# A change to a kernel

A Trainium2 kernel in raw Bass. Each change is traced through the code before it is run; then its result is given, and at the end why.

## The inputs

From the reference program:

~~~python
kernel_name = 'mk_macaron_d1_jaxref_r4_7e7b45'
_drawn_inputs = setup_inputs
def setup_inputs(seed: int=0):
    np.random.seed(seed)
    _w = jnp.asarray
    def _L0_attn_setup():
        import jax, jax.numpy as jnp
        import numpy as np
        DT = 0.01
        DAMP_MIN = 0.0005
        BATCH, SEQ, D_IN, N_STATE = (16, 512, 256, 128)
        key = jax.random.key(seed)
        k1, k2, k3, k4, k5 = jax.random.split(key, 5)
        u = jax.random.normal(k1, (BATCH, SEQ, D_IN), jnp.float32)
        A_real = jnp.minimum(jax.random.normal(k2, (N_STATE,), jnp.float32) * 0.1 - DAMP_MIN, -DAMP_MIN)
        A_imag = jax.random.normal(k3, (N_STATE,), jnp.float32)
        B = jax.random.normal(k4, (N_STATE, D_IN), jnp.float32) * 0.02
        C = jax.random.normal(k5, (D_IN, N_STATE), jnp.float32) * 0.02
        return {'u': u, 'A_real': A_real, 'A_imag': A_imag, 'B': B, 'C': C}
    _L0_attn_in = _L0_attn_setup()
    def _L0_ffn_setup():
        import jax, jax.numpy as jnp
        import numpy as np
        B, S, D, E, F = (2, 512, 256, 8, 1024)
        key = jax.random.key(seed)
        ks = jax.random.split(key, 4)
        return {'hidden_states': jax.random.normal(ks[0], (B, S, D), dtype=jnp.float32), 'Wr': jax.random.normal(ks[1], (D, E), dtype=jnp.float32) * (1.0 / np.sqrt(D)), 'W1': jax.random.normal(ks[2], (E, D, F), dtype=jnp.float32) * (1.0 / np.sqrt(D)), 'b1': jnp.zeros((E, F), dtype=jnp.float32), 'W2': jax.random.normal(ks[3], (E, F, D), dtype=jnp.float32) * (1.0 / np.sqrt(F)), 'b2': jnp.zeros((E, D), dtype=jnp.float32)}
    _L0_ffn_in = _L0_ffn_setup()
    _d = {'L0_attn_u': _L0_attn_in['u'], 'L0_attn_A_real': _L0_attn_in['A_real'], 'L0_attn_A_imag': _L0_attn_in['A_imag'], 'L0_attn_B': _L0_attn_in['B'], 'L0_attn_C': _L0_attn_in['C'], 'L0_ffn_Wr': _L0_ffn_in['Wr'], 'L0_ffn_W1': _L0_ffn_in['W1'], 'L0_ffn_b1': _L0_ffn_in['b1'], 'L0_ffn_W2': _L0_ffn_in['W2'], 'L0_ffn_b2': _L0_ffn_in['b2']}
    _x0 = _d['L0_attn_u']
    _d['L0_attn_u'] = jax.random.normal(jax.random.fold_in(jax.random.key(seed), 1), (1, 4096, 256), dtype=_x0.dtype)
    del _x0
    return _d
def setup_inputs(seed=0):
    import zlib
    import numpy as np
    out = dict(_drawn_inputs(seed))
    spreads = {'L0_ffn_b1': (0.0, 0.279), 'L0_ffn_b2': (0.0, 0.1)}
    factors = {}
    for name, (base, spread) in spreads.items():
        noise = np.random.default_rng([zlib.crc32(name.encode()), seed]).standard_normal(out[name].shape)
        drawn = base * np.exp(spread * noise) if base else spread * noise
        out[name] = jnp.asarray(drawn.astype(out[name].dtype))
    for name, factor in factors.items():
        out[name] = (out[name] * factor).astype(out[name].dtype)
    return out
~~~

## The kernel

This version passes the check below. Parts that the changes do not touch are left out, as marked.

~~~python
from contextlib import ExitStack
import concourse.bass as bass
from concourse import mybir
F32 = mybir.dt.float32
F16 = mybir.dt.float16
BF16 = mybir.dt.bfloat16
I32 = mybir.dt.int32
U32 = mybir.dt.uint32
U8 = mybir.dt.uint8
ALU = mybir.AluOpType
ACT = mybir.ActivationFunctionType
AX = mybir.AxisListType.X
ABSMAX = bass.bass_isa.ReduceOp.absmax
P = 128
T = 4096
D = 256
DC = D // P
E = 8
F = 1024
FC = F // P
N = 128
NJ = T // P
CH = 512
CT = CH // P
NC = T // CH
NT = NJ + E - 1
NTE = NT + NT % 2
XS = 5
XW = D + 4
MEAN, RSTD, STD, SHIFT = range(D, XW)
YW = D + E + 1
GR = 8
RING = 6
# ... lines 34 to 39 stand in the diff
EXPONENT = 0x7F800000
TINY = 1e-30
WE = DC * F
# ... lines 43 to 48 stand in the diff
    def link(self, instruction):
        instruction.then_inc(self.sem, 1)
        self.n += 1
        self.engine.wait_ge(self.sem, self.n)
def macaron(nc, A):
    u, out = A["L0_attn_u"][0], A["out"][0]
    x1_dram = nc.dram_tensor("x_after_ffn1", [T, XW], F32, kind="Internal").ap()
    rec_dram = {ph: nc.dram_tensor(f"records_{ph}", [T, 4], F32, kind="Internal").ap() for ph in (1, 2)}
    x2_dram = nc.dram_tensor("x_after_ssm", [T, D], F32, kind="Internal").ap()
    ctx = ExitStack()
    with ctx:
        def sb(name, shape, dt=F32):
            return ctx.enter_context(nc.sbuf_tensor(name, shape, dt))
        def sem(name):
            return ctx.enter_context(nc.semaphore(name))
        ARENA = 15872
# ... lines 65 to 80 stand in the diff
        wrc = wr9[:, :, 0:E]
        bt = sb("bt", [P, DC, N])
        ct = sb("ct", [P, YW])
# ... lines 84 to 88 left out
        state = sb("state", [P, 2])
# ... lines 90 to 100 left out
        logits = sb("logits", [P, NJ, E])
        records = sb("records", [P, NJ, 4])
        shift, rstd, halfp = (records[:, :, k] for k in range(3))
        nm2 = sb("nm2", [P, NJ])
        ssq = sb("ssq", [P, NJ])
        ve2 = sb("ve2", [P, NJ])
        rot = sb("rot", [P, 2, 2])
        spin = sb("spin", [P, 2])
# ... lines 109 to 111 left out
        sorti = sb("sorti", [P, NT, 3], I32)
        eid = sb("eid", [P, NT], I32)
        def view(at, *shape, dt=F32):
            size = 1
            for s in shape:
                size *= s
            words = size // 2 if dt in (F16, BF16) else size
            assert at + words <= ARENA
            a = big[:, 2 * E * WB + 4 * at:2 * E * WB + 4 * (at + words)].bitcast(dt)
            names = "abcd"[:len(shape)]
            if len(shape) == 1:
                return a
            return a.rearrange("p (" + " ".join(names) + ") -> p " + " ".join(names),
                               **{n: s for n, s in zip(names, shape)})
        xall = view(0, NC, CT, D)
        xt = [view(8192 + k * DC * CH, DC, CH) for k in range(2)]
        xstat = view(10240, NJ, 6)
        xmv = view(10432, NJ, 2)
        xve = view(10496, NJ)
        xneg = view(10528, NJ)
# ... lines 132 to 141 stand in the diff
        og = [view(6144 + k * XW, XW) for k in range(2)]
        xg = [view(8192 + k * D, D) for k in range(RING)]
        xng = [view(9728 + k * D, D) for k in range(2)]
        xts = [view(10240 + k * 256, 2, DC, P, dt=F16) for k in range(2)]
        xs = [view(k * CT * XW, CT, XW) for k in range(XS)]
        uns = [view(5200 + k * CT * D, CT, D) for k in range(2)]
        uts = [view(7248 + k * DC * CH, DC, CH) for k in range(2)]
        gs = view(9296, CH)
        mod = [view(9808 + k * 2 * CH, 2, CH) for k in range(2)]
# ... lines 151 to 156 left out
        recf = sb("recf", [P, RING, 4])
        psum = ctx.enter_context(nc.psum_tensor("banks", [P, 8, 512], F32))
        bank = [psum[:, k, :] for k in range(8)]
        ys = psum[:, 4:8, :]
        par_in = sem("par_in")
        xload = [sem(f"xload{c}") for c in range(NC)]
# ... lines 163 to 169 left out
        rho_in = sem("rho_in")
        rho_out = sem("rho_out")
        a_stats = sem("a_stats")
# ... lines 173 to 182 stand in the diff
        s_a = sem("s_a")
        o_stat = sem("o_stat")
# ... lines 185 to 193 left out
        w_lo = sem("w_lo")
        g_in = sem("g_in")
# ... lines 196 to 208 stand in the diff
        sx = [sem(f"s_load{k}") for k in range(XS)]
        s_store = [sem(f"s_store{k}") for k in range(XS)]
        s_un, s_ut, s_uts, s_g, s_in, s_hr, s_y, s_x2 = (
            sem(n) for n in "s_un s_ut s_uts s_g s_in s_hr s_y s_x2".split())
# ... lines 213 to 220 stand in the diff
            a = big[:, (2 * e + which) * WB:(2 * e + which + 1) * WB].bitcast(F16)
            if which == 0:
# ... lines 223 to 236 left out
        def _(sp):
            def load_x(c):
                sp.dma_start(xall[:, c], u_chunks[c]).then_inc(xload[c], 16)
            load_x(0)
            sp.dma_start(wr[:], A["L0_ffn_Wr"].rearrange("(c p) e -> p c e", p=P)).then_inc(par_in, 16)
            sp.dma_start(araw[:, 0:1], A["L0_attn_A_real"].unsqueeze(1)).then_inc(par_in, 16)
            sp.dma_start(araw[:, 1:2], A["L0_attn_A_imag"].unsqueeze(1)).then_inc(par_in, 16)
            sp.dma_start(braw, A["L0_attn_B"]).then_inc(par_in, 16)
            sp.dma_start(craw, A["L0_attn_C"].rearrange("(c p) n -> p c n", p=P)).then_inc(par_in, 16)
            sp.dma_start(b1raw, A["L0_ffn_b1"].rearrange("e (c p) -> (e c) p", p=P)).then_inc(par_in, 16)
            for c in (1, 2):
                load_x(c)
            for e in range(E):
                for c in {1: (3, 4, 5), 2: (6, 7)}.get(e, ()):
                    load_x(c)
                if e >= E - 2:
                    sp.wait_ge(a_t, (e - E + 3) * NC // 2)
                    sp.wait_ge(a_stats, (e - E + 3) * NC // 2)
                for which, W in enumerate((W1, W2)):
                    at = (2 * e + which + LAG) * WB
# ... lines 257 to 263 stand in the diff
                    for k in range(XS):
                        sp.wait_ge(s_store[k], 16 * len(range(k, NC, XS)))
                sp.dma_start(b2b, A["L0_ffn_b2"].rearrange("e d -> (e d)").partition_broadcast(P)) \
                    .then_inc(S[ph]["b2in"], 16)
            def store_records(ph):
                sp.wait_ge(S[ph]["rec_ready"], 1)
                sp.dma_start(rec_dram[ph].rearrange("(p j) k -> p j k", p=P), records[:]).then_inc(S[ph]["rec_stored"], 16)
            store_records(1)
            load_b2(1)
            for k in range(RING):
                sp.wait_ge(S[1]["scat"][k], 16 * in_slot(k))
            for c in range(XS):
                sp.dma_start(xs[c], x1_chunks[c]).then_inc(sx[c], 16)
            for c in range(NC):
                sp.wait_ge(s_x2, c + 1)
                sp.dma_start(x2_chunks[c], xs[c % XS][:, :, 0:D]).then_inc(s_store[c % XS], 16)
                new = c - 1 + XS
                if c >= 1 and new < NC:
                    sp.wait_ge(s_store[new % XS], 16 * (new // XS))
                    sp.wait_ge(s_sq, c * CT)
                    sp.dma_start(xs[new % XS], x1_chunks[new]).then_inc(sx[new % XS], 16)
            store_records(2)
            load_b2(2)
            for k in range(RING):
                sp.wait_ge(S[2]["scat"][k], 16 * in_slot(k))
        @block.gpsimd
        def _(pool):
            chain = Chain(pool, pool_chain)
            pool.iota(iota_i[:], [[1, P]], base=0, channel_multiplier=0).then_inc(iota_done, 1)
# ... lines 293 to 313 stand in the diff
                        pool.wait_ge(s_store[k], 16 * len(range(k, NC, XS)))
                def fetch(q):
# ... lines 316 to 323 stand in the diff
                def scatter(q):
                    pool.wait_ge(s["o"], q + 1)
                    o = og[q % 2] if ph == 1 else og[q % 2][:, 0:D]
                    if ph == 1:
                        ve = ve1[:, q % 2:q % 2 + 1]
                        pool.wait_ge(o_ve, q + 1)
                        chain.link(pool.tensor_tensor(o[:, RSTD:RSTD + 1], ve, mhalf[:, 0:1], ALU.pow))
# ... lines 331 to 333 left out
                    pool.indirect_dma_start(dst, bass.IndirectOffsetOnAxis(ap=sorti[:, q, 2:3].bitcast(U32), axis=0),
                                            o, None, bounds_check=T - 1, oob_is_err=False) \
# ... lines 336 to 338 left out
                for q in range(NT):
                    scatter(q)
# ... lines 341 to 350 stand in the diff
            def turned_x(c):
                act.wait_ge(a_t, c + 1)
                if c >= 2:
                    act.wait_ge(a_lg, c - 1)
                for d in range(DC):
                    last = act.copy(xt[c % 2][:, d, :], bank[2 * (c % 2) + d][:])
                last.then_inc(a_xt, 1)
            def row_sums(e, which):
                act.wait_ge(wload[2 * e + which], 16)
                src = raw(e, which)
                to = dump if which == 0 else dump.rearrange("p (f d) -> p f d", f=FC)
# ... lines 362 to 364 left out
                act.activation(to, src, ACT.Abs, accum_out=wsum[:, n:n + 1]).then_inc(w_sum, 1)
            def high_part(e, which):
# ... lines 367 to 369 left out
                if e >= 2:
                    act.wait_ge(w_lo, n - LAG + 1)
# ... lines 372 to 378 stand in the diff
            turned_x(2)
            row_sums(0, 1)
# ... lines 381 to 399 left out
                if e == 3:
                    odds(1)
# ... lines 402 to 408 stand in the diff
                        act.wait_ge(s["turned"], q - 1)
                    act.wait_ge(s["gath"][q % RING], q // RING * 32 + 32)
                    act.activation(xng[q % 2], xg[q % RING], ACT.Identity, bias=recf[:, q % RING, 0:1],
                                   scale=recf[:, q % RING, 1:2]).then_inc(s["xn"], 1)
                experts = {}
                def high_x(q):
                    e = experts[q] = act.value_load(eid[0:1, q:q + 1], min_val=0, max_val=E - 1)
                    act.wait_ge(s["turned"], q + 1)
# ... lines 417 to 423 left out
                for q in range(NT):
# ... lines 425 to 429 left out
                    for half in range(2):
# ... lines 431 to 433 left out
                        for f in range(half * 4, half * 4 + 4):
                            src = bank[2 * (q % 2) + half][:, (f % 4) * P:(f % 4 + 1) * P]
                            last = act.activation(hb[q % 2][:, f, :], src, ACT.Gelu,
# ... lines 437 to 440 left out
            for c in range(-2, NC + 2):
                n = c + 1
                if 0 <= n < NC:
# ... lines 444 to 446 left out
                    for d in range(DC):
                        last = act.copy(uts[n % 2][:, d, :], bank[d])
                    last.then_inc(s_uts, 1)
                n = c + 2
                if n < NC:
# ... lines 452 to 455 left out
                    for i in range(CT):
                        last = act.activation(uns[n % 2][:, i, :], x[:, i, 0:D], ACT.Identity, bias=x[:, i, SHIFT:SHIFT + 1],
                                              scale=x[:, i, RSTD:RSTD + 1])
                    last.then_inc(s_un, 1)
                b = c - 2
                if 0 <= b < NC:
                    act.wait_ge(s_x2, b + 1)
                    act.wait_ge(s_m2, b + 1)
                    for i in range(CT):
                        j = b * CT + i
                        if j >= 3:
                            act.wait_ge(s_sq, j - 2)
                        act.activation(waste[:, j % 3, :], xs[b % XS][:, i, 0:D], ACT.Square, bias=nm2[:, j:j + 1],
                                       accum_out=ssq[:, j:j + 1]).then_inc(s_sq, 1)
# ... lines 470 to 472 left out
        def _(dve):
            chain = Chain(dve, dve_chain)
            link = chain.link
            dve.wait_ge(iota_done, 2)
            dve.tensor_copy(iota_r[:], iota_i[:])
# ... lines 478 to 490 stand in the diff
                dve.wait_ge(xload[c], 16)
                for i in range(CT):
                    last = dve.bn_stats(xstat[:, c * CT + i, :], xall[:, c, i, :])
                last.then_inc(a_stats, 1)
                dve.wait_ge(a_stats, c + 1)
                for i in range(CT):
                    last = dve.bn_aggr(xmv[:, c * CT + i, :], xstat[:, c * CT + i, :])
                return last
# ... lines 499 to 513 left out
            for c in range(DC):
                dve.scalar_tensor_tensor(wrc[:, c, :], bank[5][:, E * FC:E * FC + E], -1.0 / D, wr[:, c, :], ALU.mult,
                                         ALU.add).then_inc(par_sb, 1)
# ... lines 517 to 563 left out
            def product_scales():
                of = lambda t, k: t[:, 0:NW].rearrange("p (e k) -> p k e", k=2)[:, k, :]
# ... lines 566 to 570 left out
                link(dve.scalar_tensor_tensor(inv2[:], of(gall, 1), 1.0 / TOP, hpow[:], ALU.mult, ALU.mult))
                link(dve.reciprocal(gall[:], gall[:]))
                link(dve.scalar_tensor_tensor(xscale[:], of(wmag, 0), SX, of(gall, 0), ALU.mult, ALU.mult))
                dve.scalar_tensor_tensor(hscale[:], of(wmag, 1), TOP, of(gall, 1), ALU.mult, ALU.mult)
                link(dve.reciprocal(hpow[:], hpow[:]))
                dve.tensor_tensor(hscale[:], hscale[:], hpow[:], ALU.mult).then_inc(inv_done, 1)
            je = lambda a: a.rearrange("p (j e) -> p j e", e=E)
            ej = lambda a: a.rearrange("p (e j) -> p e j", e=E)
# ... lines 579 to 677 stand in the diff
                    src = bank[6 + q % 2][:, 0:DC * P].rearrange("p (c t) -> p c t", c=DC)
                    sc = xscale[:, bass.ds(e, 1)]
                    dve.wait_ge(s["xt_hi"], q + 1)
                    dve.scalar_tensor_tensor(xts[q % 2][:, 1], src, sc, xts[q % 2][:, 0], ALU.mult, ALU.subtract) \
                        .then_inc(s["xt"], 1)
                def split_h(q):
# ... lines 684 to 686 left out
                    for half in range(2):
# ... lines 688 to 692 left out
                        dve.scalar_tensor_tensor(hs[q % 2][:, 1, f, :], hb[q % 2][:, f, :], sc,
                                                 hs[q % 2][:, 0, f, :], ALU.mult, ALU.subtract).then_inc(s["hsplit"], 1)
                def result(q):
                    e = experts[q]
                    if q == 0:
                        dve.wait_ge(s["b2in"], 16)
# ... lines 699 to 747 left out
            dve.tensor_scalar(xve, xmv[:, :, 1], EPS, None, ALU.add).then_inc(a_ve, 1)
            low_part(1, 0)
            low_part(1, 1)
# ... lines 751 to 757 stand in the diff
            low_part(2, 1)
            route_count(1)
# ... lines 760 to 769 left out
            route_rows(1, 3)
            route_weigh(1)
# ... lines 772 to 779 stand in the diff
            dve.sem_inc(g_in, 1)
            low_part(6, 1)
# ... lines 782 to 786 left out
            for c in range(NC + 1):
                if c < NC:
                    m, z = mod[c % 2], zz[c % 2]
                    dve.wait_ge(s_g, c + 1)
                    dve.tensor_tensor(m, bank[2].unsqueeze(1).to_broadcast([P, 2, CH]), turn[:], ALU.mult).then_inc(s_in, 1)
                    dve.wait_ge(s_in, c + 1)
                    dve.tensor_tensor_scan(z[:, 0, :], rho[:].to_broadcast([P, CH]), m[:, 0, :], state[:, 0:1],
                                           ALU.mult, ALU.add).then_inc(s_zr, 1)
                    dve.wait_ge(s_a, c + 1)
                    dve.tensor_tensor(lt[:, c % 2], bank[3][:, 0:CT * E].rearrange("p (i e) -> p i e", e=E),
                                      xs[c % XS][:, :, STD:STD + 1].to_broadcast([P, CT, E]), ALU.mult).then_inc(s_lt, 1)
                    dve.tensor_tensor_scan(z[:, 1, :], rho[:].to_broadcast([P, CH]), m[:, 1, :], state[:, 1:2],
                                           ALU.mult, ALU.add).then_inc(s_zi, 1)
# ... lines 800 to 807 stand in the diff
                        dve.wait_ge(s_y, c - 1)
                    dve.tensor_tensor(hr[c % 2], z[:, 0, :], z[:, 1, :], ALU.add).then_inc(s_hr, 1)
# ... lines 810 to 831 stand in the diff
            pe.wait_ge(const_done, 1)
            pe.wait_ge(par_in, 16 * NPAR)
            for c in range(DC):
                pe.transpose(bank[4][:, c * N:(c + 1) * N], braw[:, c * P:(c + 1) * P], ident[:])
                pe.transpose(bank[4][:, DC * N + c * P:DC * N + (c + 1) * P], craw[:, c, :], ident[:])
            pe.transpose(bank[5][:, 0:E * FC], b1raw, ident[0:E * FC, 0:E * FC])
            for c in range(DC):
                last = pe.matmul(bank[5][:, E * FC:E * FC + E], onesf, wr[:, c, :], start=(c == 0), stop=(c == DC - 1))
            last.then_inc(par_t, 1)
            def turn_rows(src, banks, done):
                for d in range(DC):
                    for i in range(CT):
                        last = pe.transpose(banks[d][:, i * P:(i + 1) * P], src[:, i, d * P:(d + 1) * P], ident[:])
                last.then_inc(done, 1)
            def route_logits(src, by, dst, done):
                for i in range(CT):
                    for d in range(DC):
                        last = pe.matmul(dst[:, i * E:(i + 1) * E], src[:, d, i * P:(i + 1) * P], by[:, d, :],
                                         start=(d == 0), stop=(d == DC - 1))
                last.then_inc(done, 1)
# ... lines 852 to 857 left out
            for c in range(NC):
                if c + 1 < NC:
                    entry_turn(c + 1)
                if c == 0:
                    pe.wait_ge(par_sb, DC)
                    for d in range(DC):
                        last = pe.matmul(bank[7][:, 0:E + 1], craw[:, d, :], wr9[:, d, :], start=(d == 0),
                                         stop=(d == DC - 1))
                    last.then_inc(par_t, 1)
                pe.wait_ge(a_xt, c + 1)
                route_logits(xt[c % 2], wrc, bank[6][:, c * CT * E:(c + 1) * CT * E], a_lg)
            def largest_bounds():
                pe.wait_ge(g_in, 1)
                pe.transpose(bank[7][0:NW + E, 0:P], bound[:], ident[:]).then_inc(g_t, 1)
                pe.wait_ge(g_max, 1)
                pe.matmul(bank[7][:, 256:256 + NW + E], gbc[0:NW + E, :], ident[0:NW + E, 0:NW + E], start=True,
# ... lines 874 to 897 stand in the diff
                    pe.wait_ge(s["xn"], q + 1)
                    if q >= 2:
                        pe.wait_ge(s["xt"], q - 1)
                    for d in range(DC):
                        last = pe.transpose(bank[6 + q % 2][:, d * P:(d + 1) * P], xng[q % 2][:, d * P:(d + 1) * P],
                                            ident[:])
                    last.then_inc(s["turned"], 1)
                def weights_of(q):
                    return pe.snap(pe.value_load(eid[0:1, q:q + 1], min_val=0, max_val=E - 1) * (2 * WB))
                def product1(q, w):
                    pe.wait_ge(s["xt"], q + 1)
                    for half in range(2):
# ... lines 910 to 916 left out
                        for f, weights in enumerate(blocks):
                            n = 0
                            for wpart in range(2):
                                for d in range(DC):
                                    for xpart in range(2 - wpart):
                                        last = pe.matmul(acc[:, f * P:(f + 1) * P], weights[wpart * DC + d],
                                                         xts[q % 2][:, xpart, d, :], start=(n == 0), stop=(n == 5))
                                        n += 1
                        last.then_inc(s["m1"], 1)
                def product2(q, w):
# ... lines 927 to 929 left out
                    for half in range(2):
# ... lines 931 to 935 left out
                        for f, (high, low) in zip(fs, parts):
                            pe.matmul(acc, hs[q % 2][:, 0, f, :], high, start=(f == 0), stop=False)
                            pe.matmul(acc, hs[q % 2][:, 0, f, :], low, start=False, stop=False)
                            last = pe.matmul(acc, hs[q % 2][:, 1, f, :], high, start=False, stop=(f == FC - 1))
                    last.then_inc(s["m2"], 1)
# ... lines 941 to 958 left out
            for c in range(-1, NC + 1):
                n = c + 1
                if n < NC:
                    pe.wait_ge(s_un, n + 1)
                    if n >= 1:
                        pe.wait_ge(s_uts, n)
# ... lines 965 to 970 stand in the diff
                        pe.wait_ge(s_m2, b)
                    for i in range(CT):
                        last = pe.matmul(ys[:, i, 0:YW], hr[b % 2][:, i * P:(i + 1) * P], ct[:], start=True, stop=True)
                    last.then_inc(s_y, 1)
                if n < NC:
# ... lines 976 to 978 left out
                    for d in range(DC):
                        last = pe.matmul(bank[2], bt[:, d, :], uts[n % 2][:, d, :], start=(d == 0), stop=(d == DC - 1))
                    last.then_inc(s_g, 1)
# ... lines 982 to 998 left out
~~~

## The check

Each version is built for the chip and then run in the instruction-level simulator with its race detector on. The run must end, and the outputs must be finite and agree with the reference within bounds. A version can fail by a data race, a semaphore race, a deadlock, NaN or inf, wrong values, a read of memory that it has not written, or a refusal by the build. The simulator fills memory that was never written with NaN and refuses most reads of bytes that still belong to an earlier tile.

## Change 1, to the kernel above

~~~diff
--- before.py
+++ after.py
@@ -34,6 +34,7 @@
 EPS = 1e-5
 DT = 0.01
 BIG = 8192.0
+HALF = T / 2.0
 SX = 2.0 ** 10
 TOP = 2.0 ** 14
 HB = float(D)
@@ -43,6 +44,7 @@
 WB = 2 * WE * 2
 LAG = 4
 NW = 2 * E
+KEEP = 16
 class Chain:
     def __init__(self, engine, sem):
         self.engine, self.sem, self.n = engine, sem, 0
@@ -65,16 +67,19 @@
         big = sb("weights_arena", [P, 2 * E * WB + 4 * ARENA], U8)
         iota_r = sb("iota_r", [P, P])
         part = sb("part", [P, 1])
-        part_b = sb("part_b", [P, NJ], BF16)
         part_i = sb("part_i", [P, 1], I32)
         iota_i = sb("iota_i", [P, P], I32)
         ident = sb("ident", [P, P])
-        earlier = sb("earlier", [P, P], BF16)
+        upto = sb("upto", [P, P], BF16)
+        mark = sb("mark", [P, P], BF16)
         ones = sb("ones", [P, P], BF16)
         one = sb("one", [P, 1])
         rev = sb("rev", [P, E])
-        iota_b = sb("iota_b", [P, P], BF16)
-        tile_start = sb("tile_start", [P, NJ], BF16)
+        slots = sb("slots", [P, P], F16)
+        tiles_at = sb("tiles_at", [P, NTE], F16)
+        names = sb("names", [P, 2, NJ, 2], F16)
+        namef = sb("namef", [P, 2, 2, NJ])
+        part32 = sb("part32", [P, 1])
         mhalf = sb("mhalf", [P, NJ])
         wr = sb("wr", [P, DC, E])
         wr9 = sb("wr9", [P, DC, E + 1])
@@ -132,10 +137,10 @@
         gbc = view(12608, P)
         onesf = view(13120, P)
         dump = view(13312, DC * F, dt=BF16)
-        sval = view(8192, NJ, 2, NTE, dt=BF16)
-        q1 = view(9472, NJ, NTE, dt=BF16)
-        onerow = view(10240, NJ, P, dt=BF16)
-        rts = {ph: [view(at + 256 * k, E * NJ) for k in range(6)] for ph, at in ((1, 14336), (2, 5200))}
+        sval = view(8192, NJ, NTE, dt=F16)
+        q1 = view(8832, NJ, NTE, dt=F16)
+        onerow = view(10240, NJ, P, dt=F16)
+        rts = {ph: view(at, 6 * E * NJ) for ph, at in ((1, 14336), (2, 5200))}
         hb = [view(k * 1024, FC, P) for k in range(2)]
         b2b = view(2048, E * D)
         hs = [view(4096 + k * 1024, 2, FC, P, dt=F16) for k in range(2)]
@@ -173,10 +178,8 @@
         a_nb = sem("a_nb")
         s_zi = sem("s_zi")
         s_zr = sem("s_zr")
-        s_b0 = sem("s_b0")
         s_aa = sem("s_aa")
         s_lt = sem("s_lt")
-        s_lgt = sem("s_lgt")
         s_m2 = sem("s_m2")
         s_sq = sem("s_sq")
         s_rstd = sem("s_rstd")
@@ -196,13 +199,11 @@
         g_t = sem("g_t")
         g_max = sem("g_max")
         g_all = sem("g_all")
-        s_gs = sem("s_gs")
-        s_mi = sem("s_mi")
         inv_done = sem("inv_done")
         S = {}
         for ph in (1, 2):
             S[ph] = {k: sem(f"{k}_{ph}") for k in (
-                "diff exps top onehot counts rec_ready rec_stored q1 starts pos row rowused sorted_sb b2in xn turned "
+                "diff exps onehot counts rec_ready rec_stored pos row rowused sorted_sb owned b2in xn turned "
                 "xt_hi xt m1 gelu h_hi hsplit m2 o_chain o").split()}
             S[ph]["gath"] = [sem(f"gath{k}_{ph}") for k in range(RING)]
             S[ph]["scat"] = [sem(f"scat{k}_{ph}") for k in range(RING)]
@@ -213,8 +214,8 @@
         W1 = A["L0_ffn_W1"].rearrange("e (c p) f -> e p c f", p=P)
         W2 = A["L0_ffn_W2"].rearrange("e (c p) d -> e p c d", p=P)
         u_chunks = u.rearrange("(n i p) d -> n p i d", p=P, i=CT)
-        x1_chunks = x1_dram.rearrange("(n i p) d -> n p i d", p=P, i=CT)
-        x2_chunks = x2_dram.rearrange("(n i p) d -> n p i d", p=P, i=CT)
+        x1_chunks = x1_dram.rearrange("(p n i) d -> n p i d", p=P, i=CT)
+        x2_chunks = x2_dram.rearrange("(p n i) d -> n p i d", p=P, i=CT)
         def in_slot(k):
             return len(range(k, NT, RING))
         def weight_parts(e, which):
@@ -257,7 +258,7 @@
                     sp.dma_start(big[:, at:at + WB].bitcast(F32).rearrange("p (c f) -> p c f", c=W.shape[2]), W[e]) \
                         .then_inc(wload[2 * e + which], 16)
             def load_b2(ph):
-                sp.wait_ge(S[ph]["sorted_sb"], 1)
+                sp.wait_ge(S[ph]["sorted_sb"], 2)
                 if ph == 1:
                     sp.wait_ge(w_lo, 2 * (E - 2) + 2)
                 else:
@@ -293,21 +294,14 @@
             pool.iota(part_i[:], [[0, 1]], base=0, channel_multiplier=1).then_inc(iota_done, 1)
             pool.memset(mhalf[:], -0.5).then_inc(iota_done, 1)
             pool.wait_ge(iota_done, 3)
-            def tile_starts(ph):
-                pool.wait_ge(S[ph]["q1"], 1)
-                pool.tensor_tensor(sval[:, :, 0, :], q1, tile_start[:].unsqueeze(2).to_broadcast([P, NJ, NTE]), ALU.mult) \
-                    .then_inc(S[ph]["starts"], 1)
             pool.wait_ge(rho_in, 1)
             pool.tensor_tensor(ev[:, 13:14], ev[:, 12:13], mhalf[:, 0:1], ALU.pow).then_inc(rho_out, 1)
             pool.wait_ge(a_ve, 1)
             chain.link(pool.tensor_tensor(rstd, xve, mhalf[:], ALU.pow))
             pool.tensor_tensor(shift, xneg, rstd, ALU.mult).then_inc(a_nb, 1)
-            tile_starts(1)
             def ffn(ph, src, dst):
                 s = S[ph]
                 table = src
-                if ph == 2:
-                    tile_starts(2)
                 pool.wait_ge(s["sorted_sb"], 1)
                 if ph == 2:
                     for k in range(XS):
@@ -316,8 +310,9 @@
                     k = q % RING
                     if q >= RING:
                         pool.wait_ge(s["o"], q - RING + 1)
-                    for to, source, index in ((xg[k], table, 0), (recf[:, k, :], rec_dram[ph], 1)):
-                        if index == 1 and q == 0:
+                    for to, source, index in ((xg[k], table, 0), (recf[:, k, :], rec_dram[ph], 2 - ph)):
+                        if q == 0 and to is not xg[0]:
+                            pool.wait_ge(s["sorted_sb"], 2)
                             pool.wait_ge(s["rec_stored"], 16)
                         pool.indirect_dma_start(to, None, source, bass.IndirectOffsetOnAxis(
                             ap=sorti[:, q, index:index + 1].bitcast(U32), axis=0)).then_inc(s["gath"][k], 16)
@@ -341,10 +336,11 @@
                     if q + RING < NT:
                         fetch(q + RING)
             ffn(1, u, x1_dram)
-            pool.wait_ge(s_sq, NJ)
-            chain.link(pool.tensor_scalar(ve2[:], ssq[:], 1.0 / D, EPS, ALU.mult, ALU.add))
-            chain.link(pool.tensor_tensor(rstd, ve2[:], mhalf[:], ALU.pow))
-            pool.tensor_tensor(shift, nm2[:], rstd, ALU.mult).then_inc(s_rstd, 1)
+            for some in (slice(0, (NC - 2) * CT), slice((NC - 2) * CT, NJ)):
+                pool.wait_ge(s_sq, some.stop)
+                chain.link(pool.tensor_scalar(ve2[:, some], ssq[:, some], 1.0 / D, EPS, ALU.mult, ALU.add))
+                chain.link(pool.tensor_tensor(rstd[:, some], ve2[:, some], mhalf[:, some], ALU.pow))
+                pool.tensor_tensor(shift[:, some], nm2[:, some], rstd[:, some], ALU.mult).then_inc(s_rstd, 1)
             ffn(2, x2_dram, out)
         @block.scalar
         def _(act):
@@ -372,7 +368,7 @@
                 act.activation(hi, raw(e, which), ACT.Copy, scale=wscale[:, n:n + 1]).then_inc(w_hi, 1)
             def odds(ph):
                 act.wait_ge(S[ph]["diff"], 1)
-                act.activation(rts[ph][1], rts[ph][0], ACT.Exp).then_inc(S[ph]["exps"], 1)
+                act.activation(rts[ph][:, E * NJ:2 * E * NJ], rts[ph][:, 0:E * NJ], ACT.Exp).then_inc(S[ph]["exps"], 1)
             turned_x(0)
             turned_x(1)
             row_sums(0, 0)
@@ -402,7 +398,7 @@
             def ffn(ph):
                 s = S[ph]
                 act.activation(spare[:], mhalf[:, 0:1], ACT.Gelu)
-                act.wait_ge(s["sorted_sb"], 1)
+                act.wait_ge(s["owned"], 1)
                 act.wait_ge(inv_done, 1)
                 def norm(q):
                     if q >= 2:
@@ -478,13 +474,19 @@
             link(dve.tensor_copy(part[:], part_i[:]))
             dve.memset(onesf, 1.0)
             dve.tensor_scalar(ident[:], iota_r[:], part[:], None, ALU.is_equal).then_inc(const_done, 1)
-            dve.tensor_scalar(earlier[:], iota_r[:], part[:], None, ALU.is_gt)
+            dve.tensor_scalar(upto[:], iota_r[:], part[:], -1.0, ALU.is_le, ALU.mult)
+            dve.tensor_scalar(mark[:], iota_r[:], part[:], BIG, ALU.is_equal, ALU.mult)
             dve.memset(ones[:], 1.0)
             dve.memset(one[:], 1.0)
             dve.tensor_scalar(rev[:], iota_r[:, 0:E], -1.0, float(E), ALU.mult, ALU.add)
-            dve.tensor_scalar(tile_start[:], iota_r[:, 0:NJ], float(P), -BIG, ALU.mult, ALU.add)
-            dve.tensor_copy(iota_b[:], iota_r[:])
-            dve.tensor_copy(part_b[:], part[:].to_broadcast([P, NJ]))
+            dve.tensor_scalar(tiles_at[:], iota_r[:, 0:NTE], float(P), BIG, ALU.mult, ALU.add)
+            dve.tensor_copy(slots[:], iota_r[:])
+            link(dve.tensor_scalar(part32[:], part[:], float(NJ), None, ALU.mult))
+            dve.tensor_scalar(namef[:, 0, 0, :], iota_r[:, 0:NJ], float(P), part[:], ALU.mult, ALU.add)
+            link(dve.tensor_scalar(namef[:, 1, 0, :], iota_r[:, 0:NJ], part32[:], None, ALU.add))
+            link(dve.tensor_scalar(namef[:, :, 1, :], namef[:, :, 0, :], HALF - 0.5, -HALF, ALU.is_gt, ALU.add))
+            dve.tensor_tensor(names[:], namef[:, :, 0, :].unsqueeze(3).to_broadcast([P, 2, NJ, 2]),
+                              namef[:, :, 1, :].unsqueeze(3).to_broadcast([P, 2, NJ, 2]), ALU.add)
             dve.memset(records[:, :, 3], 0.0)
             dve.memset(wr9[:, :, E:E + 1], 1.0 / D)
             def entry_stats(c):
@@ -579,99 +581,106 @@
             swap = lambda a: a.rearrange("p (e j) -> p j e", e=E)
             over_e = lambda a: a.unsqueeze(2).to_broadcast([P, NJ, E])
             def places(ph):
-                rt = rts[ph]
-                small = lambda k: rt[5][:, 5 * NJ + 8 * k:5 * NJ + 8 * k + 8]
-                return (rt, rt[5][:, 0:NJ], rt[5][:, NJ:2 * NJ], rt[5][:, 2 * NJ:3 * NJ], rt[5][:, 3 * NJ:4 * NJ],
-                        small(0), small(1), small(2), small(3), rt[3][:, 0:E * NJ // 2].bitcast(BF16),
-                        rt[5][:, 192:208].bitcast(BF16), rt[5][:, 208:224].bitcast(BF16))
+                at = rts[ph]
+                return (*(at[:, E * NJ * k:E * NJ * (k + 1)] for k in range(3)), at[:, 768:896].bitcast(BF16), at[:, 896:1153],
+                        *(at[:, 1160 + NJ * k:1160 + NJ * (k + 1)] for k in range(3)),
+                        *(at[:, 1256 + E * k:1256 + E * (k + 1)] for k in range(5)),
+                        *(at[:, 1296 + NJ * k:1296 + NJ * (k + 1)].bitcast(F16).rearrange("p (j k) -> p j k", k=2)
+                          for k in range(2)))
             placed = {ph: places(ph) for ph in (1, 2)}
-            def route_choose(ph):
+            def route_choose(ph, first_row, last_row):
                 s = S[ph]
-                rt, top, first, pos, tile, cnt, tiles, tend, base, onehot, slot_b, tile_b = placed[ph]
-                link(dve.tensor_reduce(top, logits[:], AX, ALU.max))
-                link(dve.tensor_tensor(je(rt[2]), logits[:], over_e(top), ALU.is_equal))
-                link(dve.tensor_tensor(je(rt[2]), je(rt[2]), rev[:].unsqueeze(1).to_broadcast([P, NJ, E]), ALU.mult))
-                link(dve.tensor_reduce(first, je(rt[2]), AX, ALU.max))
-                dve.tensor_tensor(je(onehot), rev[:].unsqueeze(1).to_broadcast([P, NJ, E]), over_e(first),
-                                  ALU.is_equal).then_inc(s["onehot"], 1)
-                dve.tensor_tensor(je(rt[0]), logits[:], over_e(top), ALU.subtract).then_inc(s["top"], 1)
+                diff, exps, work, onehot, upto_here, top, first = placed[ph][0:7]
+                n = last_row - first_row
+                rows = slice(first_row, last_row)
+                cols = slice(first_row * E, last_row * E)
+                wide = lambda a: a[:, rows].unsqueeze(2).to_broadcast([P, n, E])
+                ranks = rev[:].unsqueeze(1).to_broadcast([P, n, E])
+                link(dve.tensor_reduce(top[:, rows], logits[:, rows, :], AX, ALU.max))
+                link(dve.tensor_tensor(je(diff[:, cols]), logits[:, rows, :], wide(top), ALU.subtract))
+                link(dve.scalar_tensor_tensor(je(work[:, cols]), je(diff[:, cols]), 0.0, ranks, ALU.is_equal, ALU.mult))
+                link(dve.tensor_reduce(first[:, rows], je(work[:, cols]), AX, ALU.max))
+                dve.tensor_tensor(je(onehot[:, cols]), ranks, wide(first), ALU.is_equal).then_inc(s["onehot"], 1)
             def route_odds(ph):
-                s = S[ph]
-                rt, top, first, pos, tile, cnt, tiles, tend, base, onehot, slot_b, tile_b = placed[ph]
-                dve.wait_ge(s["top"], 1)
-                dve.wait_ge(a_nb if ph == 1 else s_rstd, 1)
-                dve.tensor_tensor(je(rt[0]), je(rt[0]), over_e(rstd), ALU.mult).then_inc(s["diff"], 1)
+                diff = placed[ph][0]
+                dve.wait_ge(a_nb if ph == 1 else s_rstd, ph)
+                dve.tensor_tensor(je(diff), je(diff), over_e(rstd), ALU.mult).then_inc(S[ph]["diff"], 1)
             def route_count(ph):
                 s = S[ph]
-                rt, top, first, pos, tile, cnt, tiles, tend, base, onehot, slot_b, tile_b = placed[ph]
+                work, upto_here = placed[ph][2], placed[ph][4]
+                count, padded, ends, base, gap = placed[ph][8:13]
+                dve.memset(upto_here[:, 0:1], 0.0)
                 dve.wait_ge(s["counts"], 1)
-                link(dve.tensor_tensor_scan(rt[4], one[:].to_broadcast([P, E * NJ]), bank[5][:, 256:512], 0.0,
-                                            ALU.mult, ALU.add))
-                dve.tensor_tensor(rt[2], rt[4], bank[5][:, 256:512], ALU.subtract)
-                ends = ej(rt[4])[:, :, NJ - 1]
-                dve.tensor_tensor(cnt[:, 1:E], ends[:, 1:E], ends[:, 0:E - 1], ALU.subtract)
-                link(dve.tensor_copy(cnt[:, 0:1], ends[:, 0:1]))
-                link(dve.tensor_scalar(tiles.bitcast(I32), cnt, float(P - 1), None, ALU.add))
-                link(dve.tensor_scalar(tend.bitcast(I32), tiles.bitcast(I32), 7, None, ALU.arith_shift_right))
-                link(dve.tensor_copy(tiles, tend.bitcast(I32)))
-                link(dve.tensor_tensor_scan(tend, one[:].to_broadcast([P, E]), tiles, 0.0, ALU.mult, ALU.add))
-                link(dve.tensor_tensor(tiles, tend, tiles, ALU.subtract))
-                link(dve.tensor_tensor(cnt, ends, cnt, ALU.subtract))
-                link(dve.scalar_tensor_tensor(base, tiles, float(P), cnt, ALU.mult, ALU.subtract))
-                link(dve.tensor_tensor(rt[2], rt[2], bank[5][:, 0:256], ALU.add))
-                link(dve.tensor_tensor(ej(rt[2]), ej(rt[2]), base.unsqueeze(2).to_broadcast([P, E, NJ]), ALU.add))
-                link(dve.tensor_tensor(ej(rt[2]), ej(rt[2]), onehot.rearrange("p (j e) -> p e j", e=E), ALU.mult))
-                link(dve.tensor_reduce(pos, swap(rt[2]), AX, ALU.add))
+                link(dve.tensor_tensor_scan(upto_here[:, 1:E * NJ + 1], one[:].to_broadcast([P, E * NJ]), bank[5][:, 256:512],
+                                            0.0, ALU.mult, ALU.add))
+                marks = upto_here[:, 0:E * NJ].rearrange("p (e j) -> p e j", e=E)[:, :, 0]
+                link(dve.tensor_tensor(count[:, 0:E - 1], marks[:, 1:E], marks[:, 0:E - 1], ALU.subtract))
+                link(dve.tensor_tensor(count[:, E - 1:E], upto_here[:, E * NJ:E * NJ + 1], marks[:, E - 1:E], ALU.subtract))
+                link(dve.tensor_scalar(padded.bitcast(I32), count, float(P - 1), None, ALU.add))
+                link(dve.tensor_scalar(padded.bitcast(I32), padded.bitcast(I32), 7, 7, ALU.arith_shift_right,
+                                       ALU.arith_shift_left))
+                link(dve.tensor_copy(count, padded.bitcast(I32)))
+                dve.tensor_tensor(gap, count, marks, ALU.add)
+                link(dve.tensor_tensor_scan(ends, one[:].to_broadcast([P, E]), count, 0.0, ALU.mult, ALU.add))
+                dve.wait_ge(s["counts"], 2)
+                link(dve.tensor_tensor(base, ends, gap, ALU.subtract))
+                link(dve.tensor_tensor(work, upto_here[:, 1:E * NJ + 1], bank[3][:, 0:E * NJ], ALU.add))
+                link(dve.tensor_tensor(ej(work), ej(work), base.unsqueeze(2).to_broadcast([P, E, NJ]), ALU.add))
+                link(dve.tensor_reduce(placed[ph][7], swap(work), AX, ALU.max))
+            def pairs(a, n, m):
+                return a.unsqueeze(2).to_broadcast([P, n, m // 2, 2])
+            def all_pairs(a, n):
+                return a.rearrange("p (m k) -> p m k", k=2).unsqueeze(1).to_broadcast([P, n, a.shape[1] // 2, 2])
             def route_tiles(ph):
                 s = S[ph]
-                rt, top, first, pos, tile, cnt, tiles, tend, base, onehot, slot_b, tile_b = placed[ph]
-                posi = tile.bitcast(I32)
+                pos, slot2, tile2 = placed[ph][7], placed[ph][13], placed[ph][14]
+                posi, sloti = placed[ph][5].bitcast(I32), placed[ph][6].bitcast(I32)
+                both = lambda a: a.unsqueeze(2).to_broadcast([P, NJ, 2])
                 link(dve.tensor_copy(posi, pos))
-                sloti = pos.bitcast(I32)
                 link(dve.tensor_scalar(sloti, posi, P - 1, None, ALU.bitwise_and))
-                tli = first.bitcast(I32)
-                link(dve.tensor_scalar(tli, posi, 7, None, ALU.arith_shift_right))
-                dve.tensor_copy(slot_b, sloti)
-                link(dve.tensor_copy(tile_b, tli))
-                dve.tensor_tensor(q1, iota_b[:, 0:NTE].unsqueeze(1).to_broadcast([P, NJ, NTE]),
-                                  tile_b.unsqueeze(2).to_broadcast([P, NJ, NTE]), ALU.is_equal).then_inc(s["q1"], 1)
-                dve.wait_ge(s["q1"], 1)
-                dve.tensor_tensor(sval[:, :, 1, :], q1, part_b[:].unsqueeze(2).to_broadcast([P, NJ, NTE]), ALU.mult).then_inc(s["pos"], 1)
+                dve.tensor_copy(slot2, both(sloti))
+                link(dve.tensor_tensor(tile2, both(pos), both(sloti), ALU.subtract))
+                by_pair = lambda a: a.rearrange("p j (m k) -> p j m k", k=2)
+                link(dve.tensor_tensor(by_pair(q1), all_pairs(tiles_at[:], NJ), pairs(tile2, NJ, NTE), ALU.is_equal))
+                dve.tensor_tensor(by_pair(sval), by_pair(q1), pairs(names[:, ph - 1], NJ, NTE), ALU.mult).then_inc(s["pos"], 1)
             def route_rows(ph, g):
-                slot_b = placed[ph][10]
+                slot2 = placed[ph][13]
                 rows = slice(GR * g, GR * g + GR)
-                dve.tensor_tensor(onerow[:, rows, :], iota_b[:].unsqueeze(1).to_broadcast([P, GR, P]),
-                                  slot_b[:, rows].unsqueeze(2).to_broadcast([P, GR, P]),
-                                  ALU.is_equal).then_inc(S[ph]["row"], 1)
+                dve.tensor_tensor(onerow[:, rows, :].rearrange("p j (m k) -> p j m k", k=2), all_pairs(slots[:], GR),
+                                  pairs(slot2[:, rows], GR, P), ALU.is_equal).then_inc(S[ph]["row"], 1)
             def route_owners(ph):
-                tend = placed[ph][7]
+                ends = placed[ph][10]
                 ntc = view(12288, NT, E)
-                link(dve.tensor_tensor(ntc, iota_r[:, 0:NT].unsqueeze(2).to_broadcast([P, NT, E]),
-                                       tend.unsqueeze(1).to_broadcast([P, NT, E]), ALU.is_ge))
+                link(dve.scalar_tensor_tensor(ntc, iota_r[:, 0:NT].unsqueeze(2).to_broadcast([P, NT, E]), float(P),
+                                              ends.unsqueeze(1).to_broadcast([P, NT, E]), ALU.mult, ALU.is_ge))
                 eidf = view(12800, NT)
                 link(dve.tensor_reduce(eidf, ntc, AX, ALU.add))
-                dve.tensor_scalar(eid[:], eidf, float(E - 1), None, ALU.min)
+                dve.tensor_scalar(eid[:], eidf, float(E - 1), None, ALU.min).then_inc(S[ph]["owned"], 1)
             def route_weigh(ph):
                 s = S[ph]
-                rt, top, first, pos, tile, cnt, tiles, tend, base, onehot, slot_b, tile_b = placed[ph]
+                exps = placed[ph][1]
                 dve.wait_ge(s["exps"], 1)
-                link(dve.tensor_reduce(halfp, je(rt[1]), AX, ALU.add))
+                link(dve.tensor_reduce(halfp, je(exps), AX, ALU.add))
                 link(dve.reciprocal(halfp, halfp))
                 dve.tensor_scalar(halfp, halfp, 0.5, None, ALU.mult).then_inc(s["rec_ready"], 1)
             def route_sorted(ph):
                 s = S[ph]
                 dve.wait_ge(s["rowused"], NJ // GR)
-                start, place = bank[4][:, 0:NT], bank[4][:, NTE:NTE + NT]
-                token, column = view(12928, NT), view(13056, NT)
-                link(dve.tensor_copy(token, start))
-                dve.tensor_scalar(column, start, BIG, 1.0 / P, ALU.add, ALU.mult)
-                link(dve.tensor_tensor(token, token, place, ALU.add))
-                dve.tensor_scalar(sorti[:, :, 0], token, BIG, float(T - 1), ALU.add, ALU.min)
-                dve.scalar_tensor_tensor(sorti[:, :, 1], place, float(NJ), column, ALU.mult, ALU.add)
-                dve.tensor_scalar(sorti[:, :, 2], token, BIG, None, ALU.add).then_inc(s["sorted_sb"], 1)
+                name = bank[4][:, 0:NT]
+                above, empty, low, high = (view(12928 + 40 * k, NT) for k in range(4))
+                link(dve.tensor_scalar(above, name, 0.0, None, ALU.is_gt))
+                dve.scalar_tensor_tensor(sorti[:, :, 0], name, HALF, above, ALU.add, ALU.subtract).then_inc(s["sorted_sb"], 1)
+                dve.tensor_scalar(empty, name, 0.0, BIG, ALU.is_equal, ALU.mult)
+                dve.wait_ge(s["sorted_sb"], 1)
+                of, up, down = (P - 1, 5, 7) if ph == 1 else (NJ - 1, 7, 5)
+                dve.tensor_scalar(low.bitcast(I32), sorti[:, :, 0], of, up, ALU.bitwise_and, ALU.arith_shift_left)
+                link(dve.tensor_scalar(high.bitcast(I32), sorti[:, :, 0], down, None, ALU.arith_shift_right))
+                link(dve.tensor_tensor(sorti[:, :, 1], low.bitcast(I32), high.bitcast(I32), ALU.add))
+                dve.tensor_tensor(sorti[:, :, 2], sorti[:, :, 1], empty, ALU.add).then_inc(s["sorted_sb"], 1)
             def ffn(ph):
                 s = S[ph]
-                dve.wait_ge(s["sorted_sb"], 1)
+                dve.wait_ge(s["sorted_sb"], 2)
+                dve.wait_ge(s["owned"], 1)
                 experts = {}
                 def split_x(q):
                     e = experts[q] = dve.value_load(eid[0:1, q:q + 1], min_val=0, max_val=E - 1)
@@ -751,7 +760,7 @@
             weight_scales(2)
             dve.wait_ge(a_lg, NC)
             link(dve.tensor_copy(logits[:], bank[6][:, 0:NJ * E].rearrange("p (j e) -> p j e", e=E)))
-            route_choose(1)
+            route_choose(1, 0, NJ)
             route_odds(1)
             low_part(2, 0)
             weight_scales(3)
@@ -772,8 +781,8 @@
             low_part(5, 0)
             weight_scales(6)
             low_part(5, 1)
+            route_sorted(1)
             route_owners(1)
-            route_sorted(1)
             low_part(6, 0)
             weight_scales(7)
             dve.wait_ge(w_sc, E)
@@ -800,8 +809,9 @@
                     dve.wait_ge(s_zr, c + 1)
                     dve.wait_ge(s_zi, c + 1)
                     zr, zi = z[:, 0, CH - 1:CH], z[:, 1, CH - 1:CH]
-                    link(dve.tensor_scalar(spin[:], rot[:, 1, :], zi, None, ALU.mult))
-                    link(dve.scalar_tensor_tensor(state[:], rot[:, 0, :], zr, spin[:], ALU.mult, ALU.add))
+                    if c + 1 < NC:
+                        link(dve.tensor_scalar(spin[:], rot[:, 1, :], zi, None, ALU.mult))
+                        link(dve.scalar_tensor_tensor(state[:], rot[:, 0, :], zr, spin[:], ALU.mult, ALU.add))
                     dve.tensor_tensor(z, z, back[:], ALU.mult).then_inc(s_aa, 1)
                     dve.wait_ge(s_aa, c + 1)
                     if c >= 2:
@@ -810,22 +820,26 @@
                 if c >= 1:
                     b = c - 1
                     x, tokens = xs[b % XS], slice(b * CT, (b + 1) * CT)
+                    if c == NC:
+                        dve.wait_ge(s_m2, b)
+                        route_choose(2, 0, b * CT)
                     dve.wait_ge(s_lt, b + 1)
                     dve.wait_ge(s_y, b + 1)
                     dve.tensor_tensor(logits[:, tokens, :], lt[:, b % 2], ys[:, :, D:D + E], ALU.add)
                     dve.scalar_tensor_tensor(nm2[:, tokens].unsqueeze(2), ys[:, :, D + E:YW], -1.0, x[:, :, MEAN:MEAN + 1],
                                              ALU.mult, ALU.subtract).then_inc(s_m2, 1)
+                    if c == NC:
+                        dve.wait_ge(s_m2, NC)
+                        route_choose(2, b * CT, NJ)
                     dve.tensor_tensor(x[:, :, 0:D], x[:, :, 0:D], ys[:, :, 0:D], ALU.add).then_inc(s_x2, 1)
-            dve.wait_ge(s_m2, NC)
-            route_choose(2)
             route_count(2)
             route_tiles(2)
             route_odds(2)
             for g in range(NJ // GR):
                 route_rows(2, g)
-            route_owners(2)
             route_weigh(2)
             route_sorted(2)
+            route_owners(2)
             ffn(2)
         @block.tensor
         def _(pe):
@@ -874,24 +888,25 @@
                           stop=True).then_inc(g_all, 1)
             def route(ph):
                 s = S[ph]
-                onehot = rts[ph][3][:, 0:E * NJ // 2].bitcast(BF16)
-                pe.wait_ge(s["onehot"], 1)
+                onehot = rts[ph][:, 768:896].bitcast(BF16)
+                pe.wait_ge(s["onehot"], ph)
                 if ph == 1:
                     pe.wait_ge(par_sb, 2 + DC)
                 by_expert = onehot.rearrange("p (j e) -> p e j", e=E)
-                counted = [bank[5][:, 256 * k:256 * k + 256].rearrange("p (e j) -> p e j", e=E) for k in range(2)]
-                pe.matmul(counted[0], earlier[:], by_expert, start=True, stop=True)
+                counted = [a.rearrange("p (e j) -> p e j", e=E) for a in (bank[3][:, 0:256], bank[5][:, 256:512])]
                 pe.matmul(counted[1], ones[:], by_expert, start=True, stop=True).then_inc(s["counts"], 1)
+                pe.matmul(counted[0], upto[:], by_expert, start=True, stop=False)
+                pe.matmul(counted[0], mark[:], by_expert, start=False, stop=True).then_inc(s["counts"], 1)
                 pe.wait_ge(s["pos"], 1)
-                pe.wait_ge(s["starts"], 1)
                 for g in range(NJ // GR):
                     pe.wait_ge(s["row"], g + 1)
                     for i in range(GR):
                         j = GR * g + i
-                        last = pe.matmul(bank[4][:, 0:2 * NTE], onerow[:, j, :], sval[:, j, :, :].rearrange("p a b -> p (a b)"),
-                                         start=(j == 0), stop=(j == NJ - 1))
+                        last = pe.matmul(bank[4][:, 0:NTE], onerow[:, j, :], sval[:, j, :], start=(j == 0),
+                                         stop=(j == NJ - 1))
                     last.then_inc(s["rowused"], 1)
-                pe.wait_ge(s["sorted_sb"], 1)
+                pe.wait_ge(s["sorted_sb"], 2)
+                pe.wait_ge(s["owned"], 1)
             def ffn(ph):
                 s = S[ph]
                 def turn_tile(q):
@@ -965,6 +980,9 @@
                     turn_rows(uns[n % 2], bank[0:2], s_ut)
                 if c >= 1:
                     b = c - 1
+                    if c == NC:
+                        for k in range(KEEP):
+                            pe.matmul(bank[0][:, 0:P], ident[:], ident[:], start=True, stop=True)
                     pe.wait_ge(s_hr, b + 1)
                     if b >= 1:
                         pe.wait_ge(s_x2, b)
~~~

### Trace

1. Hunks in order.
 - Constants: `HALF`=2048, `KEEP`=16.
 - SBUF: `upto`, `mark`, `slots`, `tiles_at`, `names`, `namef`, `part32` replace `earlier`, `iota_b`, `tile_start`, `part_b`.
 - Views: `sval`, `q1`, `onerow` become F16; `rts[ph]` becomes one 1536-word view.
 - Semaphores: `s_b0 s_lgt s_gs s_mi top q1 starts` go; `owned` comes.
 - `x1_chunks`/`x2_chunks` use `(p n i)`.
 - SP: `load_b2` waits `sorted_sb` 2.
 - Pool: `tile_starts` goes, the first gather waits less, and `rstd`/`shift` come in two slices with `s_rstd` reaching 2.
 - ACT: `odds` slices and an `owned` wait.
 - DVE: constants, all `route_*`, the last state update skipped, and `route_choose(2)` split around the last chunk.
 - PE: `counted[0]` moves to bank 3, one 40-column sort product, `KEEP` matmuls into bank 0.

2. Space in the views. `sval` is 32·40/2=640 words, 8192..8832; `q1` is 8832..9472; `onerow` is 10240..12288. `rts[1]` is 14336..15872, exactly `ARENA`. Inside it: `onehot` 768:896, `upto_here` 896:1153, three columns 1160:1256, five of eight words 1256:1296, two F16 pairs 1296:1360. None overlap.

3. Does `names` fit F16? `namef[:, 0, 0]` is 128j+p and `namef[:, 1, 0]` is 32p+j. Values below 2048 get -2048 (giving -2048..-1); the rest get -2047 (1..2048). All are integers of magnitude at most 2048, exact in F16, never zero. `tiles_at` peaks at 8192+39·128=13184, a multiple of 128 and exact where the F16 step is 8.

4. Counts. `upto[k,m]` is -1 for m≤k, so bank 3 holds minus the members at k≥m, and `mark` adds 8192 where the token belongs. Adding the inclusive scan and `base` = `ends` - padded - marks gives 8192+position for the owner. Other experts give at most 4992, so `ALU.max` selects the owner. `padded` shifts right then left by 7, giving multiples of 128. The tuple indices 7, 8:13, 13 and 14 match `places`.

5. Sorted indices. `name + HALF - above`: -1 gives 2047, 1 gives 2048. Phase 1 then has (t&127)<<5 plus t>>7 = 32p+j, which is the row of `rec_dram` and of the permuted `x1_chunks`. Phase 2 starts from row 32p+j and (r&31)<<7 plus r>>5 gives token 128j+p for `out`. Gathering records uses `2 - ph`: column 1, then column 0, both right. An empty slot adds 8192 to column 2 and is out of bounds, hence skipped. Time order in the SSM survives, because chunk n still holds tokens 128(4n+i)+p.

6. Can the first gather start too soon? `to is not xg[0]` is false only for q=0's first entry, which waits `sorted_sb` 1. That increment is on the write of `sorti[:, :, 0]`; later writes touch columns 1 and 2 only. `xg[0]` covers `sval` at 8192..8448, whose PE reads end before `rowused` 4, which `route_sorted` awaits. The record gather waits 2 and `rec_stored`. No conflict.

7. `route_owners` now follows `route_sorted`. It reads `ends` at `rts` word 1256; in phase 2 that is 6456, inside `og[1]`. ACT and PE wait `owned`, and DVE writes `og` later in its own queue. Closed by `dve.wait_ge(s["owned"], 1)` and its peers.

8. Early `route_choose(2, 0, 28)` writes 5200..6736, over `uns`. PE's last read of `uns` is at its c=6 (n=7). DVE waited `s_y` 7 at its c=7, signalled by a PE matmul from c=7, and matmuls complete in order. Logits 0..27 precede the increment behind `dve.wait_ge(s_m2, b)` with b=7. Ordered.

9. Pool slices: `s_sq` 24 then 32; `nm2[:, 0:24]` is covered because ACT awaited `s_m2` before each square. `route_odds(2)` waits `s_rstd` 2. Skipping the state update at c=7 loses nothing, since no later scan reads `state`.

10. `KEEP` matmuls write bank 0 at c=8. ACT's last read is the `uts` copy for n=7. PE needs that copy before its n=7 product at c=6; the wait itself is in the left-out 976-978, though the data need is plain. Bank 3 in phase 2: DVE's last `lt` read is at c=7, before `onehot` 2.

11. Bank 5 in phase 2. DVE at c=8, b=7 issues logits, `nm2`, then `dve.wait_ge(s_m2, NC)`, `route_choose(2, b * CT, NJ)`, and only then `dve.tensor_tensor(x[:, :, 0:D], x[:, :, 0:D], ys[:, :, 0:D], ALU.add)`. The choose ends with `.then_inc(s["onehot"], 1)`, bringing `onehot` to 2. `ys` is `psum[:, 4:8, :]`, so the add reads columns 0:256 of banks 4, 5, 6 and 7.

12. What does PE do on `onehot` 2? `pe.wait_ge(s["onehot"], ph)`, then `pe.matmul(counted[1], ones[:], by_expert, ...)` into `bank[5][:, 256:512]`. The bytes differ from the add's, but bank and all four quadrants are the same. The Trainium skill's PSUM page says a TensorE write against a VectorE read there raises a collision even at disjoint columns, and that guarding is by bank × quadrant.

13. Is there another order? PE's loop at c=8 waits `s_hr` 8 and `s_x2` 7, not 8. The add increments `s_x2` to 8 afterwards. Before the change, `route_choose(2)` followed the whole loop, so `onehot` implied the add was past; that implied edge is gone. The phase-1-only wait on `par_sb` does not help. Lines 982-998 are left out and could hold a wait before `route(2)`; no printed line shows one.

14. Timing: the add covers 1024 elements per partition, about a microsecond, and starts right after the increment that frees PE. PE needs only a semaphore hop before its 256-column write, so overlap is expected if PE has finished `KEEP` and its last `ys` products, which it has because DVE awaited `s_y` 8.

15. Weighing. Arithmetic, indices and SBUF reuse close. The one open fault is the last residual add reading bank 5 against PE's count matmul into bank 5, met in phase 2 routing. Forecast: a PSUM bank conflict reported as a data race, with the unseen PE tail as the main doubt.

Verdict before the run: it fails with a data race (chance of passing: 27 in 100).

### Result

The version failed with a data race.

~~~text
PsumBankConflict: PSUM bank conflict (core 0): PE WRITE(banks) and the earlier DVE READ(banks) both use PSUM bank 5, partitions 0-31, and nothing orders them: the earlier instruction is DVE instruction #735 and engine PE is only synchronized with DVE instructions through #734.
Prior Instruction I-10189 : DVE TensorTensor out=[dt.float32@weights_arena_set+34848:[[48640, 128], [260, 4], [1, 256]]] in=[dt.float32@weights_arena_set+34848:[[48640, 128], [260, 4], [1, 256]], dt.float32@banks_set+2048:[[4096, 128], [512, 4], [1, 256]]] op=AluOpType.add  update:S[s_x2]++1
Current Instruction I-19681 :  PE Matmult wait:S[onehot_2]>=2 out=[dt.float32@banks_set+2816:[[4096, 128], [1, 256]]] in=[dt.bfloat16@weights_arena_set+77472:[[97280, 128], [1, 8], [8, 32]], dt.bfloat16@ones_set:[[128, 128], [1, 128]]] start_tensor_calc=True stop_tensor_calc=True tile_size=(128, 128) tile_position=(0, 0)  update:S[counts_2]++1
~~~

## Trying a fix

Steps 11 to 13 found this. The message ties DVE #735, the s_x2 add over banks 4 to 7, to PE's onehot_2 count product in bank 5, which reaches only #734. The ones product needs a bank outside ys; bank 2 was last read by DVE before #734, so the count can still overlap the add.

~~~diff
--- before.py
+++ after.py
@@ -612,5 +612,5 @@
                 dve.memset(upto_here[:, 0:1], 0.0)
                 dve.wait_ge(s["counts"], 1)
-                link(dve.tensor_tensor_scan(upto_here[:, 1:E * NJ + 1], one[:].to_broadcast([P, E * NJ]), bank[5][:, 256:512],
+                link(dve.tensor_tensor_scan(upto_here[:, 1:E * NJ + 1], one[:].to_broadcast([P, E * NJ]), bank[2][:, 256:512],
                                             0.0, ALU.mult, ALU.add))
                 marks = upto_here[:, 0:E * NJ].rearrange("p (e j) -> p e j", e=E)[:, :, 0]
@@ -894,5 +894,5 @@
                     pe.wait_ge(par_sb, 2 + DC)
                 by_expert = onehot.rearrange("p (j e) -> p e j", e=E)
-                counted = [a.rearrange("p (e j) -> p e j", e=E) for a in (bank[3][:, 0:256], bank[5][:, 256:512])]
+                counted = [a.rearrange("p (e j) -> p e j", e=E) for a in (bank[3][:, 0:256], bank[2][:, 256:512])]
                 pe.matmul(counted[1], ones[:], by_expert, start=True, stop=True).then_inc(s["counts"], 1)
                 pe.matmul(counted[0], upto[:], by_expert, start=True, stop=False)
~~~

The ones product and its scan move together to bank 2. In phase 2 its last reader is the modulation at c=7, ahead of onehot 2; in phase 1 it is ACT's copy of chunk 7, covered by a_xt 8. Bank 3 stays separate, so the second count may run beside the scan. PE reuses bank 2 only after sorted_sb 2. The new risk is an unseen bank 2 user or a further fault that the conflict hid. Chance of passing: 84 in 100.

The patched version passed the check.

The run confirms that the two accesses to bank 5 were the only fault the check found, and that bank 2 is free at this point in both phases under the check; the patched version was not run on a chip. It cures the fault: PE's write and DVE's add now use different banks. No wait was added, so the change's early start is kept. The two edits, one moving the write and one its read, were tested only together.

## Why change 1 failed

The deciding rule is the one that the Trainium skill's PSUM page gives: two engines on one bank × quadrant must be ordered, whatever the columns. Before the change, `route_choose(2)` followed the whole chunk loop, so its `onehot` increment came after the last residual add.

A chip would be exposed too (not run). The page measured TensorE writes against VectorE reads at disjoint columns: an error status, and mostly wrong read data. Here that would be the last residual sum. Whether the two accesses overlap depends on timing.

The trace in hindsight. Steps 11 to 13 decided it, and they hold.

Step 7 is false in "reads `ends` at `rts` word 1256; in phase 2 that is 6456". `ends` is the third of the five eight-word fields, so it is word 1272, and in phase 2 word 6472. That is still inside `og[1]` (6404 to 6664), so its conclusion holds.

Two smaller slips change nothing. In step 6, `to is not xg[0]` is also false for the first entry of q=6, 12 and so on; it is the `q == 0` test that confines the guard to q=0. In step 8, 5200..6736 is more than the early choose writes: it writes only parts of `rts[2]`, up to word 6420, which still lie over `uns`.

Step 10 rested partly on left-out 976-978, and step 13 left the PE tail 982-998 open. The first result settles the latter: nothing there orders the add before the count product.

To carry over. When a semaphore increment is moved ahead of other work on its engine, list the PSUM banks that the work now behind it still reads or writes, and compare them by bank and quadrant, not by column, with what the released engine reads or writes there before a later wait orders it after that work.
